# A change to a kernel

A Trainium2 kernel in raw Bass. Each change is traced through the code before it is run; then its result is given, and at the end why.

## The inputs

From the reference program:

~~~python
kernel_name = 'mk_decoder_postln_d4_seqx_r8_8aa329'
~~~

The reference program's inputs, by name, type and shape:

~~~text
x: float32 [4, 512, 128]
ctx_1024: float32 [4, 154, 128]
mask_BxS2_bf1: bool [4, 154]
mask_1x1xSxS2_bk0: bool [1, 1, 512, 154]
L0_attn_Wq: float32 [128, 128]
L0_attn_bq: float32 [128]
L0_attn_Wk: float32 [128, 128]
L0_attn_bk: float32 [128]
L0_attn_Wv: float32 [128, 128]
L0_attn_bv: float32 [128]
L0_attn_Wo: float32 [128, 128]
L0_attn_bo: float32 [128]
L0_xattn_w_q: float32 [128, 128]
L0_xattn_b_q: float32 [128]
L0_xattn_w_k: float32 [128, 128]
L0_xattn_b_k: float32 [128]
L0_xattn_w_v: float32 [128, 128]
L0_xattn_b_v: float32 [128]
L0_xattn_w_out: float32 [128, 128]
L0_xattn_b_out: float32 [128]
L0_ffn_w1: float32 [512, 128]
L0_ffn_conv_w: float32 [512, 1, 3]
L0_ffn_conv_b: float32 [512]
L0_ffn_w2: float32 [128, 512]
L1_attn_Wqkv: float32 [384, 128]
L1_attn_Wproj: float32 [128, 128]
L1_attn_bproj: float32 [128]
L1_xattn_Wq: float32 [128, 128]
L1_xattn_bq: float32 [128]
L1_xattn_Wk: float32 [128, 128]
L1_xattn_bk: float32 [128]
L1_xattn_Wv: float32 [128, 128]
L1_xattn_bv: float32 [128]
L1_xattn_Wo: float32 [128, 128]
L1_xattn_bo: float32 [128]
L1_ffn_router_w: float32 [128, 16]
L1_ffn_gate_w: float32 [16, 128, 128]
L1_ffn_up_w: float32 [16, 128, 128]
L1_ffn_down_w: float32 [16, 128, 128]
L2_attn_W_qkv: float32 [128, 384]
L2_attn_W_o: float32 [128, 128]
L2_xattn_Wq: float32 [8, 8]
L2_xattn_Wk: float32 [8, 8]
L2_xattn_Wv: float32 [8, 8]
L2_xattn_Wo: float32 [128, 128]
L2_xattn_bo: float32 [128]
L2_ffn_w1_w: float32 [512, 128]
L2_ffn_w1_s: float32 [512]
L2_ffn_w2_w: float32 [512, 128]
L2_ffn_w2_s: float32 [512]
L2_ffn_h1_w: float32 [512, 512]
L2_ffn_h1_s: float32 [512]
L2_ffn_h2_w: float32 [512, 512]
L2_ffn_h2_s: float32 [512]
L2_ffn_w3_w: float32 [128, 512]
L2_ffn_w3_s: float32 [128]
L3_attn_W: float32 [128, 128]
L3_attn_b: float32 [128]
L3_xattn_Wq: float32 [128, 128]
L3_xattn_bq: float32 [128]
L3_xattn_Wk: float32 [128, 128]
L3_xattn_bk: float32 [128]
L3_xattn_Wv: float32 [128, 128]
L3_xattn_bv: float32 [128]
L3_xattn_Wo: float32 [128, 128]
L3_xattn_bo: float32 [128]
L3_ffn_Wg: float32 [8, 128, 128]
L3_ffn_Wu: float32 [8, 128, 128]
L3_ffn_Wd: float32 [8, 128, 128]
L3_ffn_Wr: float32 [128, 8]
L3_ffn_temperature: float32 [1]
~~~

## The kernel

This version passes the check below. Parts that the changes do not touch are left out, as marked.

~~~python
from contextlib import ExitStack
from dataclasses import dataclass
import numpy as np
import concourse.bass as bass
from concourse import mybir
ALU = mybir.AluOpType
ACT = mybir.ActivationFunctionType
AX = mybir.AxisListType
F32 = mybir.dt.float32
BF16 = mybir.dt.bfloat16
U8 = mybir.dt.uint8
U32 = mybir.dt.uint32
B, S, D, H, DH = 4, 512, 128, 16, 8
KC, KP = 154, 160
REM = KC - 128
QT = S // 128
# ... lines 17 to 22 left out
HALF, HH = 64, H // 2
PIECE_ROWS = 6 * DH
ROW_MASK, ROW_M, ROW_END = 48, 51, 54
RUNS_Q = [(0, 3, 0), (3, 2, 0), (5, 1, 0)]
RUNS_K = [(0, 3, 0), (3, 2, 1), (5, 1, 2)]
PACK = [
    ("ident", 128), ("center", 128), ("mean", 128), ("eps", 1), ("zero", 1),
# ... lines 30 to 48 left out
NPACK = _at
WIDE = [("f2.w1", 512), ("f2.w2", 512), ("f2.h1", 2048), ("f2.h2", 2048), ("f2.w3", 512)]
WAT, _at = {}, 0
for _name, _width in WIDE:
    WAT[_name] = (_at, _width)
    _at += _width
NWIDE = _at
CONST = [("ident", 128), ("tri_qk", 128), ("tri_kq", 128), ("rep", 128), ("lower", 128), ("ones", 128),
         ("mq3", 320), ("mr3", 256), ("band", 1152)]
CAT, _at = {}, 0
for _name, _width in CONST:
# ... lines 60 to 65 stand in the diff
    cross: bool
    rope: bool
    causal: bool
    scale: float
    mask: str
LAYERS = [
    Cfg(name="L0a", cross=False, rope=True, causal=True, scale=1.0, mask=""),
    Cfg(name="L0x", cross=True, rope=False, causal=False, scale=8 ** -0.5, mask=""),
    Cfg(name="L1x", cross=True, rope=False, causal=False, scale=8 ** -0.5, mask="keys"),
    Cfg(name="L2a", cross=False, rope=True, causal=True, scale=1.0, mask=""),
    Cfg(name="L2x", cross=True, rope=False, causal=False, scale=8 ** -0.5, mask="full"),
    Cfg(name="L3x", cross=True, rope=False, causal=False, scale=8 ** -0.5, mask="causal"),
# ... lines 78 to 85 left out
BIAS_AT = {"L0a": 0, "L0x": 4, "L1x": 6, "L3x": 8}
def max_units(L):
    if L.cross:
        return [(b, i, min(3, HH * QT - i)) for i in range(0, HH * QT, 3) for b in range(2)]
    per_bank = {3: 1, 2: 1, 1: 2, 0: 4}
    return [(b, t * HH + h, per_bank[t]) for t in (3, 2, 1, 0) for h in range(0, HH, per_bank[t]) for b in range(2)]
def pair_units(L):
    if L.cross:
        out = []
        for gp in range(2):
            out.append(("rem", gp))
# ... lines 97 to 103 left out
def value_blocks(L):
    units = pair_units(L)
    out = []
    for n, u in enumerate(units):
        if u[0] == "keys" and u[3][-1] == 1:
            where = [n - 1, n] if len(u[3]) == 1 else [n, n]
            if L.cross:
                out.append((n, u[1], 0, True, True, where, units.index(("rem", u[1] // 2))))
            else:
                out.append((n, u[1], u[2], u[2] == 0, u[2] == QT - 1, where, None))
    return out
SETUP_DONE = 16
# ... lines 116 to 118 left out
for _li, _b in FRONTS:
    PAIR_BASE.append(PAIR_BASE[-1] + len(pair_units(LAYERS[_li])))
    BLOCK_BASE.append(BLOCK_BASE[-1] + len(value_blocks(LAYERS[_li])))
    SELECT_BASE.append(SELECT_BASE[-1] + (0 if LAYERS[_li].cross else len(pair_units(LAYERS[_li]))))
def operand_dmas(F):
    L = LAYERS[FRONTS[F][0]]
    return 12 + 2 * (L.mask == "keys" or (L.name == "L2a" and FRONTS[F][1] < 3))
# ... lines 126 to 132 left out
def plan(grp):
    items = []
    def at(pos, kind, F, i=0):
        items.append((pos, len(items), kind, F, i))
    for F, (li, b) in enumerate(FRONTS):
        if li not in GROUPS[grp]:
            continue
        L = LAYERS[li]
        names = projections(L)
        for i in range(len(names)):
            at(F - 1 + 0.04 + 0.03 * i, "project", F, i)
# ... lines 144 to 150 stand in the diff
        lag = 1 if L.cross else 2
        for n in range(len(pairs)):
            at(F + 1.06 + step * n, "pair", F, n)
        for k, blk in enumerate(value_blocks(L)):
            done = F + 1.06 + step * (blk[0] + lag + 0.1)
            at(done, "value", F, k)
            if blk[4]:
                at(done + 0.02, "copy", F, blk[1])
                at(done + 0.06, "out", F, blk[1])
                if blk[1] == 3:
                    for j, kind in enumerate(("mix", "wo", "mean", "x")):
                        at(done + 0.14 + 0.08 * j, kind, F)
# ... lines 163 to 166 left out
for _plan in PLANS:
    for _kind, _F, _i in _plan:
        if _kind in ("project", "max", "turn", "out", "mix", "wo", "mean"):
            FILL[(_kind, _F, _i)] = len(FREED_AFTER)
            if _kind in ("turn", "mix", "mean") or (_kind == "project" and _i == len(projections(LAYERS[FRONTS[_F][0]])) - 1):
                _a += 1
                FREED_AFTER.append(("ring_freed_act", _a))
            else:
                _v += 1
                FREED_AFTER.append(("ring_freed_dve", _v))
# ... lines 177 to 185 left out
for _t in TAILS:
    MISC_BASE.append(MISC_BASE[-1] + (0 if _t[0] == "attn" else 3))
# ... lines 188 to 192 left out
def program(nc, d, out):
    with ExitStack() as ctx:
        def sb(name, shape, dt=F32):
            return ctx.enter_context(nc.sbuf_tensor(name, shape, dt))
        sems = {}
        def sem(name):
            if name not in sems:
                sems[name] = ctx.enter_context(nc.semaphore(name))
            return sems[name]
        pack = sb("pack", [128, NPACK])
        const = sb("const", [128, NCONST], BF16)
        XT = sb("XT", [128, B, S])
        CT = sb("CT", [128, B, KP])
        tables = sb("tables", [128, 4, S])
        QH = [sb(f"QH{i}", [128, HH * S], BF16) for i in range(3)]
        KH = [sb(f"KH{i}", [128, HH * S], BF16) for i in range(3)]
        VA = [sb(f"VA{i}", [128, QT, H, 32]) for i in range(3)]
        WORK = sb("WORK", [128, 21 * S])
        def part(at, n):
            return WORK[:, at * S:(at + n) * S]
        PB = part(0, 12).rearrange("p (n i s) -> p n i s", n=NSLOT, i=2)
        US = part(12, 4).rearrange("p (g s) -> p g s", g=4)
        TQ, TK, TRQ, TRK, RES = (part(16 + i, 1) for i in range(5))
        HQ, HK = sb("HQ", [128, 3, S], BF16), sb("HK", [128, 3, S], BF16)
        MX = sb("MX", [128, H * QT])
        MR = sb("MR", [128, H * QT])
        MP = sb("MP", [128, QT, 2, 3, HH], BF16)
        MT = sb("MT", [48, S], BF16)
        RD = sb("RD", [128, 4 * QT * 4])
        OK = [sb(f"OK{i}", [128, QT, D]) for i in range(2)]
        OT, YT, YC, SQ, RS = (sb(n, [128, S]) for n in ("OT", "YT", "YC", "SQ", "RS"))
        LV = SQ
        BO = sb("BO", [128, 7])
        MQ2 = sb("MQ2", [128, QT, KP], BF16)
        MT2 = sb("MT2", [128, S], BF16)
        MR2 = sb("MR2", [128, S], BF16)
        MU = sb("MU", [128, QT * KP], U8)
        MU2 = sb("MU2", [128, S], U8)
        MU3 = sb("MU3", [32, S], U8)
        MU4 = sb("MU4", [128, B * KP], U8)
        MF = sb("MF", [128, B, KP])
        MK = sb("MK", [3, HH, KP], BF16)
        MKF = sb("MKF", [3, KP])
        mconst = sb("mconst", [3, 1])
        ps = ctx.enter_context(nc.psum_tensor("ps", [128, 8, S], F32))
# ... lines 238 to 243 stand in the diff
        XQT = part(3, 1)
        HC, HS, HQT = (part(4 + 4 * i, 4).rearrange("p (c s) -> p c s", c=FC) for i in range(3))
        HR = part(16, 1)
        W0S, W0M, W0R = (part(17, 1)[:, 2 * i:2 * i + 2] for i in range(3))
        AM, SC, IV = (part(17, 1)[:, 8 * i + 8:8 * i + 16] for i in range(3))
        QKV1 = [part(i, 1)[:, 0:384].rearrange("p (w h e) -> p w h e", w=3, h=H) for i in range(2)]
        PR1, PV1 = ([part(2 + 8 * i + 4 * k, 4) for k in range(2)] for i in range(2))
        SC1 = [part(18, 1)[:, i * 256:(i + 1) * 256].rearrange("p (h g) -> p h g", h=H) for i in range(2)]
        MH1 = [part(19, 1)[:, 16 * i:16 * i + 16] for i in range(2)]
        RH1 = [part(19, 1)[:, 32 + 16 * i:48 + 16 * i] for i in range(2)]
        OH1 = [part(19, 1)[:, 128 + 128 * i:256 + 128 * i].rearrange("p (h e) -> p h e", h=H) for i in range(2)]
        OT1 = part(20, 1)
        EW = [part(0, 2)[:, i * 384:(i + 1) * 384] for i in range(2)]
        HID = [part(2 + i, 1) for i in range(2)]
        SG = [part(4 + i, 1) for i in range(2)]
        ACC = part(6, 4).rearrange("p (b t d) -> p b t d", b=B, t=QT)
        WC, E16 = (part(10, 1)[:, i * 256:(i + 1) * 256].rearrange("p (n e) -> p n e", e=NE) for i in range(2))
        OHF = part(11, 1).rearrange("p (n k e) -> p n k e", k=2, e=NE)
        OHB, OHS = (part(12, 1).bitcast(BF16)[:, i * 512:(i + 1) * 512].rearrange("p (n e) -> p n e", e=2 * NE)
                    for i in range(2))
        T8, I8F = (part(13, 1)[:, i * 128:(i + 1) * 128].rearrange("p (n e) -> p n e", e=8) for i in range(2))
        I8 = part(14, 1)[:, 0:128].bitcast(U32).rearrange("p (n e) -> p n e", e=8)
        RM = part(14, 1)[:, 128:144]
        R3 = [part(15, 1)[:, i * 128:(i + 1) * 128].rearrange("p (n e) -> p n e", e=NE3) for i in range(4)]
        WW = part(0, 11)
        SG2 = [part(11 + i, 1) for i in range(2)]
        G0, G1 = (part(13 + 4 * i, 4).rearrange("p (c s) -> p c s", c=FC) for i in range(2))
        FT3 = part(0, 1)
        FK3 = part(1, 1).rearrange("p (t d) -> p t d", t=QT)
        P3, PT3 = (part(2 + 4 * i, 4).rearrange("p (t s) -> p t s", t=QT) for i in range(2))
        M3, L3S, L3R = (part(10, 1)[:, i * 16:(i + 1) * 16] for i in range(3))
        OUT = part(0, 4).rearrange("p (b t d) -> p b t d", b=B, t=QT)
        def WWIDE(name, lo, n):
            return WW[:, WAT[name][0] + lo:WAT[name][0] + lo + n]
        def W(name, lo=0, n=None):
            a, w = AT[name]
            return pack[:, a + lo:a + (w if n is None else lo + n)]
        def C(name, lo=0, n=None):
            a, w = CAT[name]
            return const[:, a + lo:a + (w if n is None else lo + n)]
        RING, NRING, EXPB, UB, MISC = 0, 3, 3, 7, 7
        def keys_of(L):
# ... lines 286 to 291 stand in the diff
        def QROWS(F, b, rows):
            return QH[F % 3][HALF * b:HALF * b + rows, :].rearrange("p (h s) -> p h s", s=S)
        def KROWS(F, b, rows):
            nk = keys_of(LAYERS[FRONTS[F][0]])
            return KH[F % 3][HALF * b:HALF * b + rows, 0:HH * nk].rearrange("p (h s) -> p h s", s=nk)
        def scratch_of(F, which):
            nk = keys_of(LAYERS[FRONTS[F][0]]) if which else S
            return scratch[F % 2, which, 0:3 * D * nk].rearrange("(b a e h s) -> b a e h s", b=2, a=3, e=DH, h=HH)
        block = ctx.enter_context(nc.Block())
        def tail_x(stage_i, b):
            return stage_i - B + b + 1
# ... lines 303 to 310 left out
        def _(pe):
            filled = sem("ring_filled")
            def ring(kind, F, i=0):
                n = FILL[(kind, F, i)]
                if n >= NRING:
                    freed, count = FREED_AFTER[n - NRING]
                    pe.wait_ge(sem(freed), count)
                return ps[:, RING + n % NRING, :]
            def project(F, i):
# ... lines 320 to 324 left out
                src = CT[:, b, :] if L.cross and name[1] != "q" else XT[:, b, :]
                w = W(f"{L.name}.{name}") if name == "wv" else WROWS(L, i)
                bank = ring("project", F, i)
                if name != "wv":
                    mm = pe.matmul(bank[:, 0:src.shape[1]], w, src, start=True, stop=True)
                elif L.cross:
                    pe.matmul(bank[:, 0:128], src[:, 0:128], w, start=True, stop=True)
                    for j in range(4):
                        mm = pe.matmul(bank[32 * j:32 * j + 32, 128:256], src[:, 128:160], w, start=True, stop=True,
                                       skip_group_check=True)
                else:
                    for t in range(QT):
# ... lines 337 to 367 stand in the diff
                for t in range(QT):
                    mm = pe.transpose(bank[0:48, t * 128:t * 128 + 128], MP[:, t].rearrange("p b a h -> p (b a h)"),
                                      C("ident"))
                mm.then_inc(filled, 1)
            def score_pair(F, n):
                L = LAYERS[FRONTS[F][0]]
                N = PAIR_BASE[F] + n
                if n == 0:
                    pe.wait_ge(sem(f"maxima_loaded{F % 2}"), 32 * (F // 2 + 1))
                if N >= 2:
                    pe.wait_ge(sem("exp_done"), N - 1)
                bank = ps[:, EXPB + 2 * (N % 2):EXPB + 2 * (N % 2) + 2, :]
                u = pair_units(L)[n]
                qr, kr = ([rows(F, b, ROW_END) for b in range(2)] for rows in (QROWS, KROWS))
                masked = L.mask in ("full", "causal")
                if u[0] == "keys":
                    _, g, kt, jjs = u
                    q0 = 128 * kt if L.causal else 0
                    for i, jj in enumerate(jjs):
                        for b in range(2):
# ... lines 388 to 409 stand in the diff
                L = LAYERS[FRONTS[F][0]]
                V = VA[F % 3]
                last, g, kt, first, stops, where, rem = value_blocks(L)[k]
                if L.causal:
                    pe.wait_ge(sem("selected"), SELECT_BASE[F] + last + 1)
                else:
                    pe.wait_ge(sem("exp_done"), PAIR_BASE[F] + last + 1)
                if first and 4 * F + g >= 1:
                    pe.wait_ge(sem("outputs_copied"), 4 * F + g)
                q0 = 128 * kt if L.causal else 0
                for j in range(4):
                    jj, b = divmod(j, 2)
                    at = q0 if where[0] != where[1] else jj * (S - q0)
                    mm = pe.matmul(ps[32 * j:32 * j + 32, UB, q0:S], V[:, kt, 4 * g + j, :],
                                   PB[:, (PAIR_BASE[F] + where[jj]) % NSLOT, b, at:at + S - q0],
                                   start=first, stop=stops and rem is None, skip_group_check=True)
                if rem is not None:
                    slot = (PAIR_BASE[F] + rem) % NSLOT
                    for j in range(4):
                        jj, b = divmod(j, 2)
                        r = 32 * (2 * (g % 2) + jj)
                        mm = pe.matmul(ps[32 * j:32 * j + 32, UB, :], V[r:r + REM, 1, 4 * g + j, :],
                                       PB[r:r + REM, slot, b, :], start=False, stop=True,
                                       tile_position=(r, 32 * j), skip_group_check=True)
                mm.then_inc(sem("values_done"), 1)
            def turn_outputs(F, g):
                bank = ring("out", F, g)
                pe.wait_ge(sem("outputs_copied"), 4 * F + g + 1)
                for t in range(QT):
                    mm = pe.transpose(bank[:, t * 128:t * 128 + 128], US[:, g, t * 128:t * 128 + 128], W("ident"))
                mm.then_inc(filled, 1)
            def turn_back(F):
                bank = ring("mix", F)
                consumed(pe, "out", F, 3)
                for t in range(QT):
                    mm = pe.transpose(bank[:, t * 128:t * 128 + 128], OK[F % 2][:, t, :], W("ident"))
                mm.then_inc(filled, 1)
            def mix_outputs(F):
                bank = ring("wo", F)
# ... lines 449 to 452 left out
                pe.matmul(bank, W(f"{LAYERS[li].name}.wo"), OT[:], start=(F >= B), stop=True).then_inc(filled, 1)
            def mean_square(F):
                bank = ring("mean", F)
                pe.wait_ge(sem("squared"), TAIL_OF[("attn", F)] + 1)
                pe.matmul(bank, W("mean"), SQ[:], start=True, stop=True).then_inc(filled, 1)
# ... lines 458 to 461 left out
            def tail(T, stage):
                bank = ps[:, MISC, :]
                if stage == 6:
                    pe.wait_ge(sem("summed"), MISC_BASE[T] // 3 + 1)
                    mm = pe.matmul(bank, W("center"), YT[:], start=True, stop=True)
                else:
                    pe.wait_ge(sem("squared"), T + 1)
                    mm = pe.matmul(bank, W("mean"), SQ[:], start=True, stop=True)
                mm.then_inc(sem("misc_filled"), 1)
            def attention(grp):
# ... lines 472 to 479 stand in the diff
                        score_pair(F, i)
                    elif kind == "value":
                        value_block(F, i)
                    elif kind == "out":
                        turn_outputs(F, i)
                    elif kind == "mix":
                        turn_back(F)
                    elif kind == "wo":
                        mix_outputs(F)
                    elif kind == "mean":
# ... lines 490 to 495 left out
            def ffn0():
# ... lines 497 to 499 left out
                for b in range(B):
# ... lines 501 to 504 left out
                    for t in range(QT):
                        mm = pe.transpose(ps[:, 0, t * 128:t * 128 + 128], XT[:, b, t * 128:t * 128 + 128], W("ident"))
                    mm.then_inc(sem("x0_turned"), 1)
                    pe.wait_ge(sem("q0_rounded"), b + 1)
                    for t in range(QT):
                        mm = pe.transpose(ps[:, 1, t * 128:t * 128 + 128], XQ[:, t, :], W("ident"))
# ... lines 511 to 518 left out
                    for t in range(QT):
# ... lines 520 to 523 left out
                        for c in range(FC):
                            mm = pe.transpose(ps[:, 0, c * 128:c * 128 + 128], HS[:, c, t * 128:t * 128 + 128], W("ident"))
# ... lines 526 to 529 left out
                        for c in range(FC):
                            mm = pe.transpose(ps[:, 1, c * 128:c * 128 + 128], HR[:, c * 128:c * 128 + 128], W("ident"))
# ... lines 532 to 539 left out
            def heads1():
                all_x(STAGE_FIRST[("heads", 1)])
                def turn(n):
                    b, t = divmod(n, QT)
# ... lines 544 to 546 left out
                    pe.transpose(ps[:, 2 + b % 2, t * 128:t * 128 + 128], OH1[n % 2].rearrange("p h e -> p (h e)"),
                                 W("ident")).then_inc(sem("mixed1_turned"), 1)
# ... lines 549 to 553 left out
                for n in range(B * QT):
                    b, t = divmod(n, QT)
# ... lines 556 to 563 left out
            def routing(stage, ne, router, turned):
                all_x(STAGE_FIRST[("ffn", stage)])
                for n in range(B * QT):
                    b, t = divmod(n, QT)
                    mm = pe.matmul(ps[:, 6, n * ne:n * ne + ne], XT[:, b, t * 128:t * 128 + 128], W(router),
                                   start=True, stop=True, skip_group_check=True)
                mm.then_inc(sem(turned), 1)
            def ranks():
                pe.wait_ge(sem("onehots"), 1)
                for n in range(B * QT):
                    o = ps[:, 7, n * 2 * NE:n * 2 * NE + 2 * NE]
                    pe.wait_ge(sem("onehot_sums"), n + 1)
                    pe.matmul(o, C("lower"), OHB[:, n, :], start=(n == 0), stop=False, skip_group_check=True)
                    mm = pe.matmul(o, C("ones"), OHS[:, n, :], start=False, stop=True, skip_group_check=True)
                mm.then_inc(sem("ranked"), 1)
            def experts(stage, ne):
                pre = f"e{stage}"
                units = ne * B
                def down(n):
                    e, b = divmod(n, B)
# ... lines 584 to 586 left out
                    for t in range(QT):
                        mm = pe.matmul(ps[:, 4 + n % 2, t * 128:t * 128 + 128], HID[n % 2][:, t * 128:t * 128 + 128],
                                       EW[e % 2][:, 256:384], start=True, stop=True, skip_group_check=True)
                    mm.then_inc(sem(pre + "_down"), 1)
                for n in range(units):
                    e, b = divmod(n, B)
# ... lines 593 to 602 left out
                down(units - 1)
                for b in range(B):
                    T = TAIL_OF[(f"ffn{stage}", b)]
                    pe.wait_ge(sem(pre + "_added"), units - B + b + 1)
                    bank = misc(T)
                    for t in range(QT):
                        mm = pe.transpose(bank[:, t * 128:t * 128 + 128], ACC[:, b, t, :], W("ident"))
                    mm.then_inc(sem("misc_filled"), 1)
                    ffn_tail(f"ffn{stage}", b)
            def ffn2():
                all_x(STAGE_FIRST[("ffn", 2)])
                pe.wait_ge(sem("wide_loaded"), 16)
                for b in range(B):
# ... lines 616 to 623 left out
                    for l, name, src in ((0, "f2.h1", G0), (1, "f2.h2", G1)):
# ... lines 625 to 627 left out
                        for c in range(FC):
# ... lines 629 to 631 left out
                            for i in range(FC):
                                mm = pe.matmul(ps[:, 2 + k % 2, :], WWIDE(name, i * 512 + c * 128, 128), src[:, i, :],
# ... lines 634 to 642 left out
            def self3():
                all_x(STAGE_FIRST[("self3", 0)])
                for b in range(B):
# ... lines 646 to 648 left out
                    for t in range(QT):
                        mm = pe.matmul(ps[:, 1, t * 128:t * 128 + 128], XT[:, b, t * 128:t * 128 + 128], W("L3a.w"),
                                       start=True, stop=True, skip_group_check=True)
                    mm.then_inc(sem("f3_ready"), 1)
                    pe.wait_ge(sem("f3_copied"), 2 * b + 2)
                    for t in range(QT):
# ... lines 655 to 660 left out
                        for piece in range(3):
                            mm = pe.matmul(bank[:, lo * 128:hi * 128], C("ident"),
                                           C("band", piece * 384 + (lo - t + 1) * 128, (hi - lo) * 128),
                                           start=False, stop=(piece == 2))
                        mm.then_inc(sem("scores3"), 1)
                    for t in range(QT):
# ... lines 667 to 670 left out
                        for kt in range(QT):
                            mm = pe.transpose(ps[:, 4 + n % 2, kt * 128:kt * 128 + 128], P3[:, t, kt * 128:kt * 128 + 128],
                                              W("ident"))
# ... lines 674 to 683 left out
            pe.wait_ge(sem("setup"), SETUP_DONE)
            pe.wait_ge(sem("x_loaded"), 16)
            pe.wait_ge(sem("weights_arranged"), len(LAYERS) + 1)
            for name, at in BIAS_AT.items():
                n = 4 if name == "L0a" else 2
                pe.matmul(ps[:, MISC - 1, at:at + n], WP[:, 0:D], W(f"{name}.bq", 0, n), start=True, stop=True,
                          skip_group_check=True).then_inc(sem("biases_arranged"), 1)
            pe.wait_ge(sem("wo_centred"), len(LAYERS))
            for i, L in enumerate(LAYERS):
                bv = W(f"{L.name}.bv") if f"{L.name}.bv" in AT else W("zero")
                bo = W(f"{L.name}.bo") if f"{L.name}.bo" in AT else W("zero")
                pe.matmul(ps[:, MISC, i:i + 1], W(f"{L.name}.wo"), bv, start=True, stop=False)
                mm = pe.matmul(ps[:, MISC, i:i + 1], W("center"), bo, start=False, stop=True)
            mm.then_inc(sem("bias_ready"), 1)
# ... lines 698 to 703 stand in the diff
            attention(1)
            routing(1, NE, "f1.router", "logits1")
            ranks()
            experts(1, NE)
            attention(2)
            ffn2()
            self3()
            attention(3)
            routing(3, NE3, "f3.router", "logits3")
            experts(3, NE3)
            for b in range(B):
# ... lines 715 to 717 left out
                for t in range(QT):
                    mm = pe.transpose(ps[:, b, t * 128:t * 128 + 128], XT[:, b, t * 128:t * 128 + 128], W("ident"))
                mm.then_inc(sem("result_turned"), 1)
        @block.vector
        def _(dve):
# ... lines 723 to 727 left out
            filled, freed = sem("ring_filled"), sem("ring_freed_dve")
            def ring(kind, F, i=0):
                n = FILL[(kind, F, i)]
                dve.wait_ge(filled, n + 1)
                return ps[:, RING + n % NRING, :]
            def project(F, i):
# ... lines 734 to 740 left out
                at = BIAS_AT.get(L.name)
                bias = W("zero") if at is None else BROWS[:, at + i:at + i + 1]
                bank = ring("project", F, i)
# ... lines 744 to 747 left out
                        dve.wait_ge(sem("tables_loaded"), 32 if F < B else 64)
# ... lines 749 to 751 left out
                else:
                    nk = S if what == "q" else KP
# ... lines 754 to 756 left out
            def max_unit(F, u):
                L = LAYERS[FRONTS[F][0]]
                b, i0, cnt = max_units(L)[u]
                bank = ring("max", F, u)
                if L.cross:
                    src = bank[:, 0:cnt * KP].rearrange("p (c k) -> p c k", k=KP)[:, :, 0:KC]
                else:
                    w = 128 * (i0 // HH + 1)
                    src = bank[:, 0:cnt * w].rearrange("p (c k) -> p c k", k=w)
                dve.tensor_reduce(MX[:, 32 * b + i0:32 * b + i0 + cnt], src, AX.X, ALU.max, negate=True).then_inc(freed, 1)
            def split_maxima(F):
                consumed(dve, "max", F, len(max_units(LAYERS[FRONTS[F][0]])) - 1)
# ... lines 769 to 776 left out
            def normalise(F, g):
                o = ring("out", F, g).rearrange("p (t j r) -> p t j r", t=QT, j=4)
                rd = RD[:, 4 * QT * g:4 * QT * g + 4 * QT].rearrange("p (t j) -> p t j", t=QT)
                link(dve.reciprocal(rd, o[:, :, :, DH:DH + 1].rearrange("p t j r -> p t (j r)")))
                dst = OK[F % 2][:, :, 32 * g:32 * g + 32].rearrange("p t (j e) -> p t j e", j=4)
                dve.tensor_tensor(dst, o[:, :, :, 0:DH], rd.unsqueeze(3).broadcast_to([128, QT, 4, DH]), ALU.mult)\
                    .then_inc(freed, 1)
            def add_residual(F):
                li, b = FRONTS[F]
                bank = ring("wo", F)
# ... lines 787 to 799 left out
            def tail(T, stage, bias=None, scale=None):
# ... lines 801 to 810 left out
                elif stage == 6:
# ... lines 812 to 815 left out
            def attention(grp):
                for kind, F, i in PLANS[grp]:
                    if kind == "project":
                        project(F, i)
                    elif kind == "max":
                        max_unit(F, i)
                    elif kind == "split":
                        split_maxima(F)
                    elif kind == "out":
                        normalise(F, i)
                    elif kind == "wo":
                        add_residual(F)
                    elif kind == "x":
# ... lines 829 to 832 left out
            def scales(src, amax, scale, inv):
# ... lines 834 to 989 left out
            def experts(stage, ne):
                pre = f"e{stage}"
                units = ne * B
# ... lines 993 to 1048 left out
            dve.tensor_copy(const[:], WORK[:, 0:NCONST]).then_inc(sem("setup"), 1)
            for i in range(3):
                dve.memset(VA[i][:], 0.0).then_inc(sem("setup"), 1)
            dve.wait_ge(sem("setup"), SETUP_DONE)
            for i in range(3):
                dve.memset(VA[i][:, :, :, DH:DH + 1], 1.0).then_inc(sem("masks_ready"), 1)
# ... lines 1055 to 1069 left out
            dve.tensor_scalar(MQ2[:].rearrange("p t k -> p (t k)"), MU[:], 1.0, big, ALU.subtract, ALU.mult)\
                .then_inc(sem("masks_ready"), 1)
            dve.tensor_scalar(MT2[:], MU2[:], 1.0, big, ALU.subtract, ALU.mult).then_inc(sem("masks_ready"), 1)
            dve.memset(MR2[:], 0.0).then_inc(sem("mr2_clear"), 1)
            dve.wait_ge(sem("mr2_clear"), 1)
            dve.tensor_scalar(MR2[0:32, :], MU3[0:32, :], 1.0, big, ALU.subtract, ALU.mult).then_inc(sem("masks_ready"), 1)
            dve.wait_ge(sem("mask_keys_loaded"), 16)
            dve.tensor_copy(MF[:].rearrange("p b k -> p (b k)"), MU4[:]).then_inc(sem("mask_keys"), 1)
            dve.wait_ge(sem("setup"), SETUP_DONE)
# ... lines 1079 to 1094 left out
        def _(act):
# ... lines 1096 to 1100 left out
            filled, freed = sem("ring_filled"), sem("ring_freed_act")
            def ring(kind, F, i=0):
                n = FILL[(kind, F, i)]
                act.wait_ge(filled, n + 1)
                return ps[:, RING + n % NRING, :]
# ... lines 1106 to 1132 left out
            def copy_outputs(F, g):
# ... lines 1134 to 1136 left out
                if F:
                    act.wait_ge(filled, FILL[("out", F - 1, g)] + 1)
                act.activation(US[:, g, :], ps[:, UB, :], ACT.Copy).then_inc(sem("outputs_copied"), 1)
            def turn_back(F):
                bank = ring("mix", F)
                if F:
                    act.wait_ge(filled, FILL[("wo", F - 1, 0)] + 1)
# ... lines 1144 to 1243 left out
            def ffn2():
                for b in range(B):
# ... lines 1246 to 1251 left out
                    for l, dst, s in ((0, G1, "f2.sh1"), (1, G0, "f2.sh2")):
                        for c in range(FC):
# ... lines 1254 to 1259 left out
                            act.activation(dst[:, c, :], ps[:, 2 + k % 2, :], ACT.Gelu, scale=W(s, c, 1))\
# ... lines 1261 to 1282 left out
            def arrange(at, n, src):
                act.activation(WP[:, at * D:(at + n) * D].rearrange("p (n r h) -> p n r h", n=n, h=HH),
                               src.rearrange("p (n h r) -> p n r h", n=n, h=HH), ACT.Copy).then_inc(sem("weights_arranged"), 1)
            log_exp_tables()
            arrange(0, 1, W("ident"))
# ... lines 1288 to 1290 left out
            act.wait_ge(sem("setup"), SETUP_DONE)
# ... lines 1292 to 1309 left out
        def _(pool):
# ... lines 1311 to 1315 left out
            for i in range(3):
                for operand in (QH, KH):
                    for b in range(2):
                        pool.memset(operand[i][HALF * b + 32:HALF * b + 64, :], 1.0).then_inc(sem("setup"), 1)
            pool.wait_ge(sem("setup"), SETUP_DONE)
# ... lines 1321 to 1328 left out
            def split_operands(F):
# ... lines 1330 to 1340 left out
                if L.mask == "keys":
# ... lines 1342 to 1345 left out
                if L.mask == "keys":
# ... lines 1347 to 1350 left out
                    pool.tensor_copy(MK[:], MKF[:].unsqueeze(1).broadcast_to([3, HH, KP])).then_inc(sem("mask_rows"), 1)
            def select_causal(F, n):
                L = LAYERS[FRONTS[F][0]]
                if not L.causal:
# ... lines 1355 to 1367 left out
            def attention(grp):
                for kind, F, i in PLANS[grp]:
                    if kind == "load":
                        split_operands(F)
                    elif kind == "pair":
# ... lines 1373 to 1390 left out
        def _(sp):
            split = AT["split"][0]
            sp.dma_start(XT[:], d["xT"]).then_inc(sem("x_loaded"), 16)
            sp.dma_start(pack[:, 0:split], d["pack"][:, 0:split]).then_inc(sem("pack_loaded0"), 16)
            sp.dma_start(WORK[:, 0:NCONST], d["const"]).then_inc(sem("const_loaded"), 16)
            for b in range(2):
                sp.dma_start(tables[HALF * b:HALF * b + HALF], d["tables"][0:DH, 0:4, :].unsqueeze(1).broadcast_to([DH, HH, 4, S]))\
                    .then_inc(sem("tables_loaded"), 16)
            sp.dma_start(pack[:, split:NPACK], d["pack"][:, split:NPACK]).then_inc(sem("pack_loaded1"), 16)
            sp.dma_start(CT[:], d["cT"]).then_inc(sem("context_loaded"), 16)
            sp.dma_start(MU[:], d["mask_q"]).then_inc(sem("mask_loaded"), 16)
            sp.dma_start(MU2[:], d["mask_k"][0:128, :]).then_inc(sem("mask_loaded"), 16)
            sp.dma_start(MU3[0:32, :], d["mask_k"][128:160, :]).then_inc(sem("mask_loaded"), 16)
            sp.dma_start(mconst[:], d["mconst"]).then_inc(sem("mconst_loaded"), 16)
            sp.dma_start(MU4[:], d["mask_c"][0:1, :].broadcast_to([128, B * KP])).then_inc(sem("mask_keys_loaded"), 16)
            sp.wait_ge(sem("setup"), SETUP_DONE)
            for i in range(3):
# ... lines 1408 to 1413 stand in the diff
                par = F % 3
                loaded = sem(f"operands_loaded{par}")
                nk = keys_of(L)
                if F >= 2:
                    sp.wait_ge(sem(f"operands_loaded{(F - 2) % 3}"), operands_total(F - 2))
                sp.wait_ge(sem("queries_split"), F + 1)
                for b2 in range(2):
                    sp.dma_start(scratch_of(F, 0)[b2].rearrange("a e h s -> (e h) a s"), HQ[HALF * b2:HALF * b2 + HALF]).then_inc(sem("queries_written"), 16)
                sp.wait_ge(sem("keys_split"), F + 1)
                for b2 in range(2):
                    sp.dma_start(scratch_of(F, 1)[b2].rearrange("a e h s -> (e h) a s"), HK[HALF * b2:HALF * b2 + HALF, :, 0:nk])\
                        .then_inc(sem("keys_written"), 16)
                if F >= 3:
                    sp.wait_ge(sem("scores_ready"), PAIR_BASE[F - 2])
                else:
                    sp.wait_ge(sem("mask_rows_clear"), 16 * 6)
                for which, dst, runs, written in ((0, QH, RUNS_Q, "queries_written"), (1, KH, RUNS_K, "keys_written")):
                    sp.wait_ge(sem(written), 32 * (F + 1))
                    width = HH * (nk if which else S)
                    for slot, cnt, first in runs:
                        for b2 in range(2):
                            r = HALF * b2 + DH * slot
                            sp.dma_start(dst[par][r:r + DH * cnt, 0:width],
                                         scratch_of(F, which)[b2, first:first + cnt].rearrange("a e h s -> (a e) (h s)"))\
                                .then_inc(loaded, 16)
                for b2 in range(2):
                    r = HALF * b2 + ROW_MASK
                    if L.mask == "keys":
                        sp.wait_ge(sem("mask_rows"), b + 1)
                        sp.dma_start(KH[par][r:r + 3, 0:HH * KP], MK[:]).then_inc(loaded, 16)
                    elif L.name == "L2a" and b < 3:
                        sp.dma_start(KH[par][r:r + 3, :], d["zrow"][:, 0:HH, :]).then_inc(loaded, 16)
            def load_maxima(F):
                consumed(sp, "turn", F)
                for b in range(2):
                    r = HALF * b + ROW_M
                    sp.dma_start(QH[F % 3][r:r + 3, :], MT[24 * b:24 * b + 24, :]).then_inc(sem(f"maxima_loaded{F % 2}"), 16)
            def load_expert(stage, e, src):
                if e >= 2:
                    sp.wait_ge(sem(f"e{stage}_down"), B * (e - 1))
                sp.dma_start(EW[e % 2], src[e]).then_inc(sem(f"e{stage}_weights{e % 2}"), 16)
            def attention(grp):
                for kind, F, i in PLANS[grp]:
                    if kind == "load":
                        load_operands(F)
                    elif kind == "turn":
                        load_maxima(F)
            attention(0)
            sp.wait_ge(sem("x_done"), STAGE_FIRST[("ffn", 0)])
            for b in range(2):
                sp.dma_start(tables[HALF * b:HALF * b + HALF], d["tables"][0:DH, 4:8, :].unsqueeze(1).broadcast_to([DH, HH, 4, S]))\
                    .then_inc(sem("tables_loaded"), 16)
            attention(1)
            sp.wait_ge(sem("x_done"), STAGE_FIRST[("ffn", 1)])
# ... lines 1468 to 1470 left out
            sp.wait_ge(sem("x_done"), STAGE_FIRST[("ffn", 2)])
            sp.dma_start(WW, d["wide"]).then_inc(sem("wide_loaded"), 16)
            attention(3)
            sp.wait_ge(sem("x_done"), STAGE_FIRST[("ffn", 3)])
            for e in range(NE3):
                load_expert(3, e, d["experts3"])
            for b in range(B):
                sp.wait_ge(sem("result_ready"), b + 1)
                sp.dma_start(out[b].rearrange("(t p) d -> p t d", p=128), OUT[:, b, :, :]).then_inc(sem("stored"), 16)
            sp.wait_ge(sem("stored"), 16 * B)
            sp.wait_ge(sem("mconst_loaded"), 16)
def _constants():
    eye = np.eye(128, dtype=np.float32)
    r = np.arange(128)
    neg = np.float32(-1e30)
    c = {"ident": eye, "center": eye - np.float32(1 / 128), "mean": np.full((128, 128), 1 / 128, np.float32),
         "eps": np.full((128, 1), 1e-5, np.float32), "zero": np.zeros((128, 1), np.float32),
         "iota": np.tile(np.arange(NE, dtype=np.float32), (128, 1))}
    q, k = r[:, None], r[None, :]
    rep = np.zeros((128, 128), np.float32)
    for j in range(4):
        rep[np.arange(32), 32 * j + np.arange(32)] = 1
    mq3 = np.zeros((128, 2, KP), np.float32)
    for t in range(2):
        mq3[:, t, :] = np.where(np.arange(KP)[None, :] > 128 * t + q, neg, 0)
    mr3 = np.zeros((128, 256), np.float32)
    mr3[0:32] = np.where(128 + np.arange(32)[:, None] > np.arange(256)[None, :], neg, 0)
    dist = np.abs(np.arange(384)[None, :] - 128 - q)
    left = np.where(dist < 10, (dist - 10) * 0.01, 0).astype(np.float32)
    band = np.zeros((128, 3, 384), np.float32)
    for i in range(3):
        band[:, i] = (left.view(np.uint32) & np.uint32(0xFFFF0000)).view(np.float32)
        left = left - band[:, i]
    bf = {"ident": eye, "tri_qk": np.where(k > q, neg, 0), "tri_kq": np.where(q > k, neg, 0), "rep": rep,
          "lower": (q < k).astype(np.float32), "ones": np.ones((128, 128), np.float32),
          "mq3": mq3.reshape(128, 320), "mr3": mr3, "band": band.reshape(128, 1152)}
    const = np.concatenate([np.asarray(bf[n], np.float32) for n, _ in CONST], 1)
# ... lines 1508 to 1522 left out
    for i in range(3):
        pieces.append((np.array([left], np.float32).view(np.uint32) & np.uint32(0xFFFF0000)).view(np.float32)[0])
        left = np.float32(left - pieces[-1])
    return c, const, tables, np.array(pieces, np.float32).reshape(3, 1)
def kernel(**inputs):
# ... lines 1528 to 1530 left out
    c, const, tables, mconst = _constants()
# ... lines 1532 to 1575 left out
    def by_rows(w):
        o, i = w.shape
# ... lines 1578 to 1580 left out
    ctx = np.zeros((B, KP, D), np.float32)
# ... lines 1582 to 1603 left out
~~~

## The check

Each version is built for the chip and then run in the instruction-level simulator with its race detector on. The run must end, and the outputs must be finite and agree with the reference within bounds. A version can fail by a data race, a semaphore race, a deadlock, NaN or inf, wrong values, a read of memory that it has not written, or a refusal by the build. The simulator fills memory that was never written with NaN and refuses most reads of bytes that still belong to an earlier tile. The race detector takes semaphore waits and drains, with what follows from them, as order. Queue order serves between TensorE's matmuls and transposes, except in the row-tile case below; on another engine it does not order a compute instruction's write after an earlier compute instruction's read, whatever the distance. It also counts as data races, when nothing orders them, two engines on one PSUM bank and 32-partition quadrant, reads included; two matmuls from different row tiles of one tiling mode into one bank and quadrant; and two Pool instructions in which different Q7 cores both read or both write the same 16 partitions, the cores being counted from each operand's start partition. A wait on an engine's compute instruction covers its earlier compute instructions. Most reads of SBUF or PSUM bytes last written under another tensor's name are refused, padding included.

## Change 1, to the kernel above

~~~diff
--- before.py
+++ after.py
@@ -60,6 +60,7 @@
     CAT[_name] = (_at, _width)
     _at += _width
 NCONST = _at
+NMASK = CAT["band"][0]
 @dataclass
 class Cfg:
     name: str
@@ -144,7 +145,7 @@
         at(F - 1 + 0.30, "load", F)
         units = max_units(L)
         for u in range(len(units)):
-            at(F + 0.80 * u / len(units), "max", F, u)
+            at(F + 0.80 * (u - u % 2) / len(units), "max", F, u)
         at(F + 0.81, "split", F)
         at(F + 0.84, "turn", F)
         pairs, step = pair_units(L), 0.98 / len(pair_units(L))
@@ -238,6 +239,9 @@
         WM = sb("WM", [128, 8])
         WP = sb("WP", [128, ROWS_TOTAL * D])
         BROWS = sb("BROWS", [128, 10])
+        CS = sb("CS", [128, NMASK], BF16)
+        MQ2S = sb("MQ2S", [128, QT, KP], BF16)
+        MT2S = sb("MT2S", [128, S], BF16)
         scratch = nc.dram_tensor("scratch", (2, 2, 3 * D * S), BF16, kind="Internal").ap()
         WQ1, WQ2 = part(0, 1), part(1, 1)
         XQ = part(2, 1).rearrange("p (t d) -> p t d", t=QT)
@@ -286,6 +290,21 @@
             return KP if L.cross else S
         def WROWS(L, i):
             return WP[:, (ROWS_AT[L.name] + i) * D:(ROWS_AT[L.name] + i + 1) * D]
+        def mask_parts(b, mask, at, n):
+            h = slice(HALF * b, HALF * b + HALF)
+            if mask == "full_qk":
+                rows = MQ2[h].rearrange("p t k -> p (t k)"), MQ2S[h].rearrange("p t k -> p (t k)")
+            elif mask == "full_kq":
+                rows = MT2[h], MT2S[h]
+            else:
+                rows = const[h, CAT[mask][0]:], CS[h, CAT[mask][0]:]
+            eye = CAT["ident"][0]
+            return ((const[h, eye:eye + 128], rows[0][:, at:at + n]), (CS[h, eye:eye + 128], rows[1][:, at:at + n]))
+        def tail_mask(b, mask):
+            h = slice(HALF * b, HALF * b + HALF)
+            c = (const, CS)[b]
+            lhsT = c[h, CAT["rep"][0]:CAT["rep"][0] + 128]
+            return (lhsT, MR2[h]) if mask == "full" else (lhsT, c[h, CAT["mr3"][0]:CAT["mr3"][0] + 256])
         def consumed(eng, kind, F, i=0):
             freed, count = FREED_AFTER[FILL[(kind, F, i)]]
             eng.wait_ge(sem(freed), count)
@@ -337,31 +356,40 @@
                         mm = pe.matmul(bank[:, t * 128:t * 128 + 128], src[:, t * 128:t * 128 + 128], w,
                                        start=True, stop=True, skip_group_check=True)
                 mm.then_inc(filled, 1)
-            def max_unit(F, u):
+            def max_units_of(F, u):
                 L = LAYERS[FRONTS[F][0]]
                 if u == 0:
                     pe.wait_ge(sem(f"operands_loaded{F % 3}"), operands_total(F))
-                b, i0, cnt = max_units(L)[u]
+                units = max_units(L)[u:u + 2]
+                cnt = units[0][2]
                 rows = ROW_M if L.mask == "keys" else ROW_MASK
-                qr, kr = QROWS(F, b, rows), KROWS(F, b, rows)
-                bank = ring("max", F, u)
+                qr, kr = ([f(F, b, rows) for b in range(2)] for f in (QROWS, KROWS))
+                banks = [ring("max", F, u), ring("max", F, u + 1)]
+                width = KC if L.cross else 128 * (units[0][1] // HH + 1)
+                pitch = KP if L.cross else width
+                masks = []
                 for c in range(cnt):
-                    t, h = divmod(i0 + c, HH)
-                    q = qr[:, h, t * 128:t * 128 + 128]
-                    if L.cross:
-                        o = bank[:, c * KP:c * KP + KC]
-                        masked = L.mask == "full" or (L.mask == "causal" and t < 2)
-                        mm = pe.matmul(o, q, kr[:, h, 0:KC], start=True, stop=not masked, skip_group_check=True)
-                        if masked:
-                            m = MQ2[:, t, 0:KC] if L.mask == "full" else C("mq3", t * KP, KC)
-                            mm = pe.matmul(o, C("ident"), m, start=False, stop=True, skip_group_check=True)
-                    else:
-                        w = 128 * (t + 1)
-                        o = bank[:, c * w:c * w + w]
-                        mm = pe.matmul(o, q, kr[:, h, 0:w], start=True, stop=False, skip_group_check=True)
-                        mm = pe.matmul(o[:, w - 128:w], C("ident"), C("tri_qk"), start=False, stop=True,
-                                       skip_group_check=True)
-                mm.then_inc(filled, 1)
+                    t = (units[0][1] + c) // HH
+                    if L.mask == "full":
+                        masks.append(("full_qk", c * pitch, t * KP, KC))
+                    elif L.mask == "causal" and t < 2:
+                        masks.append(("mq3", c * pitch, t * KP, KC))
+                    elif L.causal:
+                        masks.append(("tri_qk", c * pitch + width - 128, 0, 128))
+                mms = [None, None]
+                for c in range(cnt):
+                    t, h = divmod(units[0][1] + c, HH)
+                    for b in range(2):
+                        mms[b] = pe.matmul(banks[b][:, c * pitch:c * pitch + width], qr[b][:, h, t * 128:t * 128 + 128],
+                                           kr[b][:, h, 0:width], start=(c == 0), stop=not masks, skip_group_check=True)
+                for part in range(2):
+                    for mask, o, at, n in masks:
+                        for b in range(2):
+                            lhsT, rhs = mask_parts(b, mask, at, n)[part]
+                            mms[b] = pe.matmul(banks[b][:, o:o + n], lhsT, rhs, start=False, stop=(part == 1),
+                                               skip_group_check=True)
+                for b in range(2):
+                    mms[b].then_inc(filled, 1)
             def turn_maxima(F):
                 bank = ring("turn", F).bitcast(BF16)
                 pe.wait_ge(sem("maxima_split"), F + 1)
@@ -388,22 +416,22 @@
                             mm = pe.matmul(bank[:, b, q0 * (len(jjs) == 1) + i * (S - q0):][:, 0:S - q0],
                                            kr[b][:, 2 * g + jj, kt * 128:kt * 128 + 128], qr[b][:, 2 * g + jj, q0:S],
                                            start=True, stop=not masked, skip_group_check=True)
-                    for b in range(2):
-                        if L.mask == "full":
-                            mm = pe.matmul(bank[:, b, :], C("ident"), MT2[:], start=False, stop=True, skip_group_check=True)
-                        elif L.mask == "causal":
-                            mm = pe.matmul(bank[:, b, 0:128], C("ident"), C("tri_kq"), start=False, stop=True,
-                                           skip_group_check=True)
+                    if masked:
+                        mask, n = ("full_kq", S) if L.mask == "full" else ("tri_kq", 128)
+                        for part in range(2):
+                            for b in range(2):
+                                lhsT, rhs = mask_parts(b, mask, 0, n)[part]
+                                mm = pe.matmul(bank[:, b, 0:n], lhsT, rhs, start=False, stop=(part == 1),
+                                               skip_group_check=True)
                 else:
                     for r in range(4):
                         for b in range(2):
                             mm = pe.matmul(bank[32 * r:32 * r + 32, b, :], kr[b][:, 4 * u[1] + r, 128:160],
                                            qr[b][:, 4 * u[1] + r, :], start=True, stop=not masked, skip_group_check=True)
-                    for b in range(2):
-                        if L.mask == "full":
-                            mm = pe.matmul(bank[:, b, :], C("rep"), MR2[:], start=False, stop=True, skip_group_check=True)
-                        elif L.mask == "causal":
-                            mm = pe.matmul(bank[:, b, 0:256], C("rep"), C("mr3"), start=False, stop=True,
+                    if masked:
+                        for b in range(2):
+                            lhsT, rhs = tail_mask(b, L.mask)
+                            mm = pe.matmul(bank[:, b, 0:rhs.shape[1]], lhsT, rhs, start=False, stop=True,
                                            skip_group_check=True)
                 mm.then_inc(sem("scores_ready"), 1)
             def value_block(F, k):
@@ -472,8 +500,8 @@
                 for kind, F, i in PLANS[grp]:
                     if kind == "project":
                         project(F, i)
-                    elif kind == "max":
-                        max_unit(F, i)
+                    elif kind == "max" and i % 2 == 0:
+                        max_units_of(F, i)
                     elif kind == "turn":
                         turn_maxima(F)
                     elif kind == "pair":
@@ -698,6 +726,7 @@
             pe.wait_ge(sem("bias_done"), 1)
             pe.wait_ge(sem("context_loaded"), 16)
             pe.wait_ge(sem("masks_ready"), 6)
+            pe.wait_ge(sem("halves_swapped"), 16 * 7)
             attention(0)
             ffn0()
             heads1()
@@ -1408,6 +1437,14 @@
                 for b in range(2):
                     sp.dma_start(KH[i][HALF * b + ROW_MASK:HALF * b + ROW_M, :], d["zrow"][:, 0:HH, :])\
                         .then_inc(sem("mask_rows_clear"), 16)
+            for dst, src, ready, n in ((CS[:], const[:, 0:NMASK], "setup", SETUP_DONE),
+                                       (MQ2S[:].rearrange("p t k -> p (t k)"), MQ2[:].rearrange("p t k -> p (t k)"), "masks_ready", 6),
+                                       (MT2S[:], MT2[:], "masks_ready", 6)):
+                sp.wait_ge(sem(ready), n)
+                for b in range(2):
+                    sp.dma_start(dst[HALF * b:HALF * b + HALF], src[HALF - HALF * b:2 * HALF - HALF * b])\
+                        .then_inc(sem("halves_swapped"), 16)
+            sp.dma_start(MR2[HALF:HALF + 32, :], MR2[0:32, :]).then_inc(sem("halves_swapped"), 16)
             def load_operands(F):
                 li, b = FRONTS[F]
                 L = LAYERS[li]
~~~

### Trace

1. The hunks, in order.
   - `NMASK = CAT["band"][0]`: 6·128 + 320 + 256 = 1344 columns.
   - `plan`: the odd "max" item takes its even partner's position; ring numbering changes.
   - New SBUF: CS, MQ2S, MT2S.
   - `mask_parts` and `tail_mask`: 64-partition slices of the masks and of the identity/rep matrix.
   - `max_units_of`: two ring banks filled together, masks last, two increments of `ring_filled`.
   - `score_pair`: masks split into halves, one row half per PSUM bank.
   - PE `attention`: odd "max" items skipped.
   - PE gains `halves_swapped >= 112`; SP gains seven DMAs.

2. Ring numbering. `max_units` yields b = 0, 1 alternately with the same i0 and cnt. Cross: 11 · 2 = 22 units. Self: 16 + 16 + 8 + 4 = 44. Both are even, so `max_units(L)[u:u + 2]` always holds a pair. Are u and u+1 neighbours in FILL? Their positions are the same float and the tie key `len(items)` is consecutive, so no item can sort between them. PE therefore fills n and n+1 at that place. DVE still walks both items and waits `filled >= n + 1`, then n + 2.

3. Deadlock in the ring? `ring("max", F, u)` waits for fill n−3 to be freed, and `ring("max", F, u + 1)` for n−2. Both fills come before this pair, and PE has already issued their increments, so their consumers can run. With three banks, pair (5, 6) uses banks 2 and 0 and waits for fills 2 and 3; pair (7, 8) uses banks 1 and 2 and waits for 4 and 5. No wait names a fill inside the pair, so no cycle forms.

4. Increments. `mms[0]` is the last matmul into banks[0] and `mms[1]` the last into banks[1]; in the final inner loop b = 0 comes before b = 1. The Trainium skill's TensorE page says matmuls start and complete in program order, so the count reaches n+1 exactly when bank 0 is whole. DVE may then read banks[0] while the last matmul writes banks[1]; these are different banks, so no collision arises.

5. Written bits. Only c = 0 has start=True, and the scores of every later c arrive with start=False. By the Trainium skill's PSUM page, `first_mm` clears the bits of the whole 2 KiB bank in the quadrants written; M = 128 covers all four. So c = 1 (columns 160..313 for cross) finds clear bits and overwrites. The masks then accumulate on set bits: tri_qk for t = 3 at 0 + 512 − 128 = 384..511, mq3 at c·160, width 154. Starting each c would have cleared earlier bits before the masks, and the code does not. DVE reads `[:, :, 0:KC]`, skipping the six unwritten columns per chunk. The last cross unit has cnt = 2, and 320 columns fit.

6. Row tiles in one bank. Could two 64-row tiles meet in one bank? Scores for b use partitions 64b onward, K = 48 or 51. `mask_parts(b)` slices const, CS, MQ2, MQ2S with the same `h`, so both parts for bank b lie in row tile b. Bank 0 sees only row tile 0 and bank 1 only row tile 64. When a ring bank changes parity, as fill 5 (b = 0) into bank 2 followed by fill 8 (b = 1), PE has waited for DVE's release of fill 5, which followed PE's increment. In `score_pair`, EXPB banks are indexed by b, and the same b selects operands.

7. Values of the halves. Take b = 0: const rows 0..63 of ident times mask rows 0..63 reach outputs 0..63 and add 0 elsewhere; -1e30 · 0 = 0. CS[0:64] holds const[64:128], so the second part delivers mask rows 64..127 to outputs 64..127. For b = 1: const[64:128], then CS[64:128] = const[0:64]. Both sums equal ident·mask. MQ2S and MT2S are swapped by the same DMA loop.

8. `tail_mask`. rep is nonzero only in rows 0..31. For b = 0, const[0:64] is used with MR2[0:64], whose rows 32..63 are memset to zero. For b = 1, CS[64:128] = const[0:64], so rep's rows sit at 64..95; MR2[64:96] receives MR2[0:32] by DMA, and 96..127 are zero. mr3 under "causal" comes from the same CS half. Score matmuls have started all four quadrants first, so the start=False mask adds.

9. Names in scope. `for part in range(2)` makes `part` local to the two PE functions, and neither calls the outer `part`. In `score_pair`, `mask, n = ...` overwrites parameter n; N, `u` and the waits were computed before, and nothing later uses n. Odd "max" items fall through the elif chain; lines 490 to 495 are left out, but load, split and copy items also fall through PE's chain, so nothing printed catches them.

10. The copies' producers. const's copy is one of the setup increments: DVE 1 + 3 memsets, Pool 3·2·2 = 12, total 16 = SETUP_DONE. For MQ2, MT2 and MR2: masks_ready receives 3 (VA) + 1 + 1 + 1 = 6, MR2's masked write last, which itself follows `mr2_clear`. SP's wait of 6 thus covers the memset of MR2[64:96] before the DMA overwrites it. Source partitions 0..31 and destination 64..95 are disjoint.

11. The wait of 112. DMAs: 3 buffers · 2 halves + 1 = 7, times 16 = 112, the only increments. Waiting for the full sum needs every DMA landed, so partial counts cannot satisfy it. PE's waits precede `attention(0)`, so every mask read follows. All new names are written on all 128 partitions.

12. Does SP's earlier blocking make a cycle? The masks need mask_loaded DMAs, which SP issued before its setup wait, as are x, pack, const and context. DVE's lines 1055 to 1069 are left out; printed PE work before attention depends on no later SP DMA. The chain ends at loads already queued.

13. Operands and space. All mask operands are BF16 at partition 0 or 64 with K = 64, n ≤ 512, legal for TensorE; the DMAs change no dtype. Added bytes per partition: 2688 + 1280 + 1024 = 4992. NPACK and ROWS_TOTAL are left out, so the total cannot be formed; the printed buffers leave tens of KiB for pack and WP.

14. Weighing. No fault stands. The riskiest new access is the masks accumulating after several chunks share one bank under a single start; `start=(c == 0)` closes it, with the `h` slices keeping each bank to one row tile. The remaining doubt is SBUF space and the unprinted lines. The forecast is a pass.

Verdict before the run: it passes the check (chance of passing: 84 in 100).

### Result

The version passed the check. It also gave the right result on a Trainium2 chip.

## Why change 1 passed

A near version failed with a data race:

~~~text
PsumBankConflict: PSUM bank conflict (core 0): DVE READ(ps) and the earlier PE WRITE(ps) both use PSUM bank 2, partitions 0-31, and nothing orders them: the earlier instruction is PE instruction #37 and engine DVE is only synchronized with PE instructions through #36.
Prior Instruction I-108 :  PE Matmult wait:S[ring_freed_dve]>=5 out=[dt.float32@ps_set+1024:[[4096, 128], [1, 512]]] in=[dt.float32@XT_set+512:[[2048, 128], [1, 512]], dt.float32@WP_set+128:[[2176, 128], [1, 128]]] start_tensor_calc=True stop_tensor_calc=True tile_size=(128, 128) tile_position=(0, 0)  update:S[ring_filled]++1
[cut]
~~~

From that version to this one:

~~~diff
--- before.py
+++ after.py
@@ -146,5 +146,5 @@
         units = max_units(L)
         for u in range(len(units)):
-            at(F + 0.80 * u / len(units), "max", F, u)
+            at(F + 0.80 * (u - u % 2) / len(units), "max", F, u)
         at(F + 0.81, "split", F)
         at(F + 0.84, "turn", F)
~~~

The place most easily broken is `ring_filled`, a bare counter. DVE's `dve.wait_ge(filled, n + 1)` is valid only if PE fills in FILL order. `max_units_of` now fills u and u+1 together, and PE skips the odd item, so the two must hold consecutive numbers. `0.80 * (u - u % 2) / len(units)` gives both the same position, with neighbouring tie keys.

The near version kept `0.80 * u / len(units)`. For a 44-unit front 0, u = 2 sits at 0.036 and u = 3 at 0.055, while `project` 0 of front 1 sits at 0.04. FILL then runs max 2, project, max 3, but PE issues max 2, max 3, project. The increment of max 3 satisfies DVE's wait for the project's bank.

The message agrees: PE #37 writes bank 2 from `XT_set+512` (b = 1) and `WP_set+128`, DVE reads it, and DVE is synchronized only through #36. In the printed PE code only `project` multiplies WP by XT into a ring bank, so #37 is a project of b = 1; only its place as `project` 0 of front 1 rests on FRONTS and the sort, which are not printed.

The rule comes from the code (count equals fill index) and from the check's ban on two engines unordered in one bank and quadrant.

The trace in hindsight. Step 2 decided it: the same float and consecutive tie keys keep the pair adjacent in FILL, which is exactly the line the near version lacked. Step 4 completes it with the increment order.

Step 6 is false in "K = 48 or 51" as said of all scores: that holds for the maxima, while `score_pair` uses `ROW_END`, 54. Its conclusion stands, as 54 rows still fit one 64-row tile.

Step 2 rested on the unprinted sort and step 9 on the unprinted end of PE's chain. Step 13's space doubt is settled by the build, and step 5's shared start by the correct values in the check and on the chip. Step 14 ranked the shared start above the fill numbering, though the near version broke on the latter.

To carry over. When a producer merges two steps that share one counting semaphore, check that the schedule which numbers the fills also makes them adjacent, so no other fill falls between them.
